# A change to a kernel

A Trainium2 kernel in Tile. Each change is traced through the code before it is run; then its result is given, and at the end why.

## The inputs

From the reference program:

~~~python
kernel_name = 'mk_cond_resid_d1_seqx_r2_bb4d94'
~~~

The reference program's inputs, by name, type and shape:

~~~text
x: float32 [64, 128, 512]
fside_16xSxS_0: float32 [16, 128, 128]
cond_64: float32 [64, 64]
mask_BxS_bk0: bool [64, 128]
L0_cond_g_in: float32 [512]
L0_cond_null_attn_bias: float32 [16]
L0_cond_Wq: float32 [512, 1024]
L0_cond_Wkv: float32 [512, 128]
L0_cond_Wo: float32 [1024, 512]
L0_cond_g_out: float32 [512]
~~~

## The kernel

This version passes the check below. Parts that the changes do not touch are left out, as marked.

~~~python
from contextlib import ExitStack
import concourse.bass as bass
import concourse.tile as tile
from concourse import mybir
from concourse.masks import make_identity
from concourse._compat import with_exitstack
FP = mybir.dt.float32
U8 = mybir.dt.uint8
AF = mybir.ActivationFunctionType
ALU = mybir.AluOpType
AX = mybir.AxisListType
PSUM = bass.MemoryType.PSUM
@with_exitstack
def kernel_body(
    ctx: ExitStack,
    tc: tile.TileContext,
    x: bass.AP,
    attn_bias: bass.AP,
    cond: bass.AP,
    mask: bass.AP,
    g_in: bass.AP,
    null_bias: bass.AP,
# ... lines 23 to 27 left out
):
    nc = tc.nc
    B, N, DIM = x.shape
    H = attn_bias.shape[0]
    DH = w_kv.shape[1] // 2
    P = 128
    KC = DIM // P
    NC = H // 2
    HC = NC // 2
    GB = 4
    NG = B // GB
    TOK = GB * N
    KVN = 2 * DH
    Q = 32
    NQ = P // Q
    NF = NC // 2
    R8 = 2 * NF
    NL = DH
    ROW = 1 + NL + N + 1
    LK, UK = slice(1, 1 + NL), slice(1 + NL, 1 + NL + N)
    assert NQ == GB and NQ == KC
    EPS = 1e-5
    NEG = -1.0e38
    XB = 3
    assert N == P and DH == 64 and TOK == 512
    ctx.enter_context(tc.manual_schedule())
    const = ctx.enter_context(tc.tile_pool(name="const", bufs=1))
    ps_s = ctx.enter_context(tc.tile_pool(name="ps_s", bufs=1, space=PSUM))
    ps_q = ctx.enter_context(tc.tile_pool(name="ps_q", bufs=1, space=PSUM))
    ps_y = ctx.enter_context(tc.tile_pool(name="ps_y", bufs=1, space=PSUM))
    ps_w = ctx.enter_context(tc.tile_pool(name="ps_w", bufs=2, space=PSUM))
    xp = ctx.enter_context(tc.tile_pool(name="xp", bufs=XB))
    rp = ctx.enter_context(tc.tile_pool(name="rp", bufs=2))
    xs, res, m8s = {}, {}, {}
    def load_x(m):
# ... lines 63 to 70 left out
        xs[m] = pool.tile([P, DIM], FP, tag=tag, name=f"x_{m}", **kw)
# ... lines 72 to 78 left out
    def load_res(b):
        if b == B - 1:
            res[b] = hp.tile([P, DIM], FP, tag="y", name=f"res_{b}", bufs=3)
        else:
            pool, tag = (xp, "x") if b >= B - 4 else (rp, "res")
            res[b] = pool.tile([P, DIM], FP, tag=tag, name=f"res_{b}")
        nc.sync.dma_start(out=res[b], in_=x[b])
    gp = ctx.enter_context(tc.tile_pool(name="gp", bufs=2))
    def load_mask(g):
        m8s[g] = gp.tile([P, TOK], U8, tag="m8", name=f"m8_{g}")
        nc.sync.dma_start(
            out=m8s[g],
            in_=mask[g * GB : (g + 1) * GB].rearrange("b n -> (b n)").partition_broadcast(P),
        )
    wq = const.tile([P, KC, H * DH], FP, name="wq")
    gin = const.tile([P, KC], FP, name="gin")
    gin8 = const.tile([P, KC], FP, name="gin8")
    wkv = const.tile([P, KC, KVN], FP, name="wkv")
    nkv = const.tile([P, 1], FP, name="nkv")
    nbp = const.tile([P, R8], FP, name="nbp")
    nv2 = const.tile([P, 1], FP, name="nv2")
    nbh = const.tile([P, H], FP, name="nbh")
    biasp = const.tile([P, R8, ROW], FP, name="biasp")
    later = const.tile([P, ROW], FP, name="later")
    wo = const.tile([P, NC, DIM], FP, name="wo")
    gob = const.tile([P, DIM], FP, name="gob")
    wq_r = w_q.rearrange("(kc p) f -> p kc f", p=P)
    half = slice(0, NF * P), slice(NF * P, NC * P)
    def load_wq(eng, kc, h):
        eng.dma_start(out=wq[:, kc, half[h]], in_=wq_r[:, kc, half[h]])
# ... lines 109 to 122 left out
    def load_second():
        for m in range(XB + 1, 2 * GB):
            load_x(m)
        nc.sync.dma_start(
            out=nkv, in_=cond[0:2].rearrange("r d -> (r d)").unsqueeze(1)
        )
        nc.sync.dma_start(out=nbh, in_=null_bias.partition_broadcast(P))
        load_mask(0)
        for i in range(2):
            load_bias(i)
        load_mask(1)
    def load_null_value():
        for r in range(2):
            nc.sync.dma_start(
                out=nv2[r * DH : (r + 1) * DH, :], in_=cond[1].unsqueeze(1)
            )
    def quad(s):
        return slice(s * Q, (s + 1) * Q)
    def load_bias(i):
        bias_r = attn_bias.rearrange("(u f r) i j -> u r i f j", u=2, r=2)
        for u in range(2):
            rows = quad(2 * i + u)
            for r in range(2):
                rf = slice(r * NF, (r + 1) * NF)
                nc.sync.dma_start(
                    out=biasp[rows, rf, LK], in_=bias_r[u, r, quad(i), :, 0:NL]
                )
                nc.sync.dma_start(
                    out=biasp[rows, rf, UK], in_=bias_r[u, r, quad(NQ - 1 - i)]
                )
# ... lines 153 to 165 left out
    def null_columns():
        for s in range(NQ):
            u = s % 2
            nc.vector.tensor_copy(
                nbp[quad(s)].rearrange("p (r f) -> p r f", r=2),
                nbh[quad(s), u * R8 : (u + 1) * R8].rearrange("p (f r) -> p r f", r=2),
            )
    def null_shift(lo, hi):
        for k in range(lo, hi):
            row = biasp[:, k, 1 : ROW - 1]
            nc.vector.scalar_tensor_tensor(
                row, row, nbp[:, k : k + 1], later[:, 1 : ROW - 1], ALU.subtract, ALU.add
            )
    def load_late():
        nc.sync.dma_start(out=wo, in_=w_o.rearrange("(c p) e -> p c e", p=P))
        nc.sync.dma_start(out=gob, in_=g_out.partition_broadcast(P))
    sp = ctx.enter_context(tc.tile_pool(name="sp", bufs=2))
    bp = ctx.enter_context(tc.tile_pool(name="bp", bufs=2))
    hp = ctx.enter_context(tc.tile_pool(name="hp", bufs=2))
    small = ctx.enter_context(tc.tile_pool(name="small", bufs=4))
    ident = bp.tile([P, P], FP, tag="kept", name="ident", bufs=1)
    make_identity(nc, ident)
    nhalf = const.tile([P, 1], FP, name="nhalf")
# ... lines 189 to 191 left out
    warm = const.tile([P, 1], FP, name="warm")
    nc.scalar.activation(warm, nhalf, AF.Exp)
    mneg = const.tile([P, GB, ROW], FP, name="mneg")
    nc.gpsimd.memset(mneg[:, :, 0 : ROW : ROW - 1], 0.0)
    dp = ctx.enter_context(tc.tile_pool(name="dp", bufs=2, space=bass.MemoryType.DRAM))
    xT, qT, kT, vr = {}, {}, {}, {}
    stats = {}
    def norm_stats(m, power=True):
        st = small.tile([P, 6], FP, tag="st", name=f"st_{m}")
        nc.vector.bn_stats(st, xs[m])
        mv = small.tile([P, 2], FP, tag="mv", name=f"mv_{m}")
        nc.vector.bn_aggr(mv, st)
        rstd = small.tile([P, 1], FP, tag="rstd", name=f"rstd_{m}")
        nc.vector.tensor_scalar(rstd, mv[:, 1:2], EPS, None, ALU.add)
        stats[m] = mv, rstd
        if power:
            norm_pow(m)
    def norm_pow(m):
        rstd = stats[m][1]
        nc.gpsimd.tensor_tensor(rstd, rstd, nhalf, ALU.pow)
    xnmr = {}
    def norm_nmr(m):
        mv, rstd = stats[m]
        nmr = small.tile([P, 1], FP, tag="nmr", name=f"nmr_{m}")
        nc.vector.tensor_scalar(nmr, mv[:, 0:1], rstd, -1.0, ALU.mult, ALU.mult)
        xnmr[m] = nmr
    def norm_apply(m):
        if m >= GB and m not in xnmr:
            norm_nmr(m)
        mv, rstd = stats.pop(m)
        xm = xs[m]
        if m < GB:
            nc.vector.tensor_scalar(
                xm, xm, mv[:, 0:1], rstd, ALU.subtract, ALU.mult
            )
        else:
            nc.scalar.activation(
                xm, xm, AF.Identity, bias=xnmr.pop(m), scale=rstd
            )
    xbs = {}
    def tokens_T(m):
        g, t = divmod(m, GB)
        if g not in xbs:
            xbs[g] = hp.tile([P, NQ, KC, NQ, Q], FP, tag="xb", name=f"xb_{g}", bufs=1)
        nc.vector.transpose(
            xbs[g][:, :, :, t, :].rearrange("p j c q -> p c j q"),
            xs.pop(m).rearrange("p (c j k) -> p c j k", c=KC, k=Q),
        )
    xds = {}
    def tokens_out(g):
        xds[g] = dp.tile([P, NQ, KC * NQ * Q], FP, tag="xd", name=f"xd_{g}")
        nc.sync.dma_start(
            out=xds[g], in_=xbs.pop(g).rearrange("p j c t q -> p j (c t q)")
        )
    def tokens_in(g):
        xT[g] = gp.tile([P, GB, KC, N], FP, tag="xT", name=f"xT_{g}")
        xd = xds.pop(g).rearrange("(i p) j e -> j p i e", p=Q)
        for j in range(NQ):
            nc.sync.dma_start(
                out=xT[g][j * Q : (j + 1) * Q].rearrange("p i c n -> p i (c n)"),
                in_=xd[j],
            )
    def kv_mm(m):
        g, t = divmod(m, GB)
        pkv = ps_w.tile([P, 2 * N], FP, tag="w", name=f"pkv_{m}")
        for kc in range(KC):
            nc.tensor.matmul(
                pkv,
                wkv[:, kc, :],
                xT[g][:, t : t + 2, kc, :],
                start=(kc == 0),
                stop=(kc == KC - 1),
            )
        return pkv
    vts, vds = {}, {}
    def kv_out(m, pkv):
        g, t = divmod(m, GB)
        if t == 0:
            kT[g] = hp.tile([P, NQ, GB, Q], FP, tag="kT", name=f"kT_{g}")
        nc.vector.tensor_scalar(
            kT[g][:, :, t : t + 2, :],
            pkv.rearrange("p (t i q) -> p i t q", t=2, q=Q),
            nkv,
            None,
            ALU.subtract,
        )
    vtile = {}
    def values_T(g):
        vtile[g] = hp.tile([P, NQ, GB, Q], FP, tag="vt", name=f"vt_{g}", bufs=1)
        nc.vector.transpose(vtile[g][DH:], kT[g][DH:])
    def values_send(g):
        if g not in vtile:
            values_T(g)
        vt = vtile.pop(g)
        vds[g] = dp.tile([Q, NQ, GB, 2, Q], FP, tag="vd", name=f"vd_{g}")
        for c in range(2):
            nc.sync.dma_start(
                out=vds[g][:, :, :, c, :], in_=vt[DH + c * Q : DH + (c + 1) * Q]
            )
    def keys_send(g):
        nc.sync.dma_start(out=kT[g][DH:], in_=kT[g][:DH])
    def values_fetch(g):
        vr[g] = hp.tile([P, NQ, GB, DH], FP, tag="vr", name=f"vr_{g}", bufs=1)
        vd = vds.pop(g).rearrange("p j t c d -> p (j t c d)")
        for s in range(NQ):
            nc.sync.dma_start(
                out=vr[g][quad(s)].rearrange("p j t d -> p (j t d)"), in_=vd
            )
    HK, HT, HF = KC // 2, TOK // 2, H * DH // 2
    lo_k, hi_k = slice(0, HK), slice(HK, KC)
    lo_t, hi_t = slice(0, HT), slice(HT, TOK)
    wS = const.tile([P, 3, HK, HF], FP, name="wS")
# ... lines 304 to 308 left out
    GH, FH = GB // 2, NF // 2
    def q_tile(g, fp):
        for h in range(2):
            slot = 2 * fp + h if g % 2 == 0 else fp + 2 * h
            qT[g, fp, h] = gp.tile(
                [P, FH, GH, NQ, 2, Q], FP, tag=f"q{slot}", name=f"qT_{g}_{fp}_{h}", bufs=1
            )
    def q_part(g, c, h):
        f = c % NF
        if (g, f // FH, h) not in qT:
            q_tile(g, f // FH)
        return qT[g, f // FH, h][:, f % FH, :, :, c // NF, :]
    def weight_sum(k):
        o, p, m, op = {
            1: (s1, a21, a22, ALU.add),
            2: (s2, s1, a11, ALU.subtract),
            4: (s4, a12, s2, ALU.subtract),
            3: (s3, a11, a21, ALU.subtract),
        }[k]
        nc.vector.tensor_tensor(o, p, m, op)
    def token_sum(g, k):
        xS[g, k] = gp.tile([P, GB // 2, HK, N], FP, tag=f"xS{k}", name=f"xS{k}_{g}", bufs=1)
        lo, hi = xT[g][:, 0 : GB // 2], xT[g][:, GB // 2 :]
        b11, b12 = lo[:, :, lo_k], hi[:, :, lo_k]
        b21, b22 = lo[:, :, hi_k], hi[:, :, hi_k]
        p, m = {
            1: (b12, b11),
            2: (b22, xS.get((g, 1))),
            3: (b22, b12),
            4: (b21, xS.get((g, 2))),
        }[k]
        nc.gpsimd.tensor_tensor(xS[g, k], p, m, ALU.subtract)
    LEAF = 2
    LEAVES = 2, 4, 3, 1, 5
    wL = const.tile([P, len(LEAVES), 3, FH, P], FP, name="wL")
    xL, xL15, leaves = {}, {}, {}
    def by_block(tag):
        return prod[tag].rearrange("p (t i q) -> p t i q", t=2, i=NQ)
    def leaf_blocks(k):
        w = {1: a11, 2: a12, 3: s4, 4: a22, 5: s1}[k].rearrange("p k (f r m) -> p k r f m", r=2, m=P)
        return w[:, 0, 0], w[:, 1, 0], w[:, 0, 1], w[:, 1, 1]
    def leaf_weights(k, j, on=nc.gpsimd):
        w11, w12, w21, w22 = leaf_blocks(k)
        t1, t2, t4 = (wL[:, LEAVES.index(k), i] for i in range(3))
        o, p, m, op = {
            1: (t1, w21, w22, ALU.add),
            2: (t2, t1, w11, ALU.subtract),
            4: (t4, w12, t2, ALU.subtract),
            3: (w21, w11, w21, ALU.subtract),
        }[j]
        on.tensor_tensor(o, p, m, op)
    def leaf_tokens(g, k):
        b = {
            1: lambda: xT[g][:, 0:GH, lo_k],
            2: lambda: xT[g][:, 0:GH, hi_k],
            3: lambda: xT[g][:, GH:, hi_k],
            4: lambda: xS[g, 4],
            5: lambda: xS[g, 1],
        }[k]()
        return b[:, 0, 0], b[:, 1, 0], b[:, 0, 1], b[:, 1, 1]
    def leaf_sums(g, k, on=nc.gpsimd):
        n = 4 if k == 3 else 3
        if k in (1, 5):
            if g not in xL15:
                xL15[g] = bp.tile([P, 2, 3, N], FP, tag="kept", name=f"xL15_{g}", bufs=1)
            xL[g, k] = xL15[g][:, k // 5]
        else:
            xL[g, k] = gp.tile([P, n, N], FP, tag=f"xL{k}", name=f"xL{k}_{g}", bufs=1)
# ... lines 377 to 381 left out
    def leaf(c, k, stage, on):
# ... lines 383 to 386 left out
        if stage == 0 and on == "T":
            leaves[k] = ps_w.tile([P, 3, N], FP, tag="w", name=f"pl{k}_{g}_{f}")
# ... lines 389 to 396 left out
        def mm(to, w, t, start=False):
            nc.tensor.matmul(to, w, t, start=start, stop=True, skip_group_check=True)
        def onto(o, p):
            nc.vector.tensor_tensor(o, p, o, ALU.add)
        def one(p):
            return p.rearrange("p (i q) -> p i q", i=NQ)
        def two(p):
            return p.rearrange("p a (i q) -> p a i q", i=NQ)
# ... lines 405 to 425 left out
    def product(g, f, k, pool, tag, start=True):
        if start:
            prod[tag] = pool.tile([P, HT], FP, tag=tag, name=f"p{tag}_{g}_{f}_{k}")
# ... lines 429 to 448 left out
    def keep(tag, name):
        if "all" not in kept:
            kept["all"] = bp.tile([P, 3, HT], FP, tag="kept", name="kept", bufs=1)
        kept[name] = kept["all"][:, ("p1", "u2", "u3").index(name)]
        nc.scalar.copy(kept[name], prod[tag])
    chain, turn = {}, {}
    def q_pair(c):
        g, f = divmod(2 * c + 4, GB)
        return g, f // FH, f
    def q_rows(g, fp, u, h):
        return qT[g, fp, h][:, :, :, :, u, :]
    def pair_block(tag):
        return chain[tag].rearrange("p f t (i q) -> p f t i q", i=NQ)
    def split(c, k, stage, on):
# ... lines 463 to 466 left out
        if stage == 0 and on == "T":
            if k == 1:
                q_tile(g, fp)
            chain[tag] = ps_q.tile([P, FH, GH, N], FP, tag=tag, name=f"p{tag}_{g}_{f}_{k}")
            turn[k] = bp.tile([P, 1 + k // 5, N], FP, tag=f"turn{k}", name=f"turn{k}_{g}_{f}", bufs=1)
# ... lines 472 to 478 left out
        def mm(to, w, t, start=False):
            nc.tensor.matmul(to, w, t, start=start, stop=True, skip_group_check=True)
        def add(o, p, m):
            nc.vector.tensor_tensor(o, p, m, ALU.add)
# ... lines 483 to 527 left out
    def pair_copy(c, k):
        g, fp, f = q_pair(c)
        nc.scalar.copy(q_rows(g, fp, k - 6, 7 - k), pair_block("a"))
    def pair_sum(c, u):
        g, fp, f = q_pair(c)
        nc.vector.tensor_tensor(
            q_rows(g, fp, u, 1), pair_block("c"), q_rows(g, fp, u, 1 - u), ALU.add
        )
    def q_out(g, c, toks, tag, name=None):
        o = q_part(g, c, toks.start // HT)
        p = prod[tag].rearrange("p (t i q) -> p t i q", t=2, i=NQ)
        if name is None:
            nc.scalar.copy(o, p)
        else:
            k = kept.pop(name).rearrange("p (t i q) -> p t i q", t=2, i=NQ)
            nc.vector.tensor_tensor(o, p, k, ALU.add)
    S, nmax, rsum = {}, {}, {}
    def mask_neg(g):
        m8 = m8s.pop(g).rearrange("p (t j) -> p t j", t=GB)
        for keys, m in ((LK, m8[:, :, 0:NL]), (UK, m8)):
            nc.vector.tensor_scalar(
                mneg[:, :, keys], m, 0.0, NEG, ALU.is_equal, ALU.mult
            )
    def bias_add(b):
        g, t = divmod(b, GB)
        pool, kw = (hp, dict(tag="xb", bufs=1)) if b == B - 2 else (gp, dict(tag="xT")) if b == B - 1 else (sp, dict(tag="s"))
        S[b] = pool.tile([P, R8, ROW], FP, name=f"s_{b}", **kw)
        nc.gpsimd.tensor_tensor(
            S[b],
            biasp,
            mneg[:, t].unsqueeze(1).broadcast_to([P, R8, ROW]),
            ALU.add,
        )
    KEYS = LK, UK
    WITH_NULL = slice(0, 1 + NL), slice(1 + NL, ROW)
# ... lines 563 to 577 left out
    def scores_upper(b, pool, tags):
        if len(tags) == 1:
            ps = pool.tile([P, 2, NF, N], FP, tag=tags, name=f"ps_{b}_1")
            heads(b, 1, [ps[:, r] for r in range(2)])
            pss[b, 1] = [(slice(0, R8), ps)]
        else:
            ps = [pool.tile([P, NF, N], FP, tag=t, name=f"ps_{b}_1{r}") for r, t in enumerate(tags)]
            heads(b, 1, ps)
            pss[b, 1] = [(slice(r * NF, (r + 1) * NF), ps[r]) for r in range(2)]
    def scores_lower(bs):
        low = [
            ps_q.tile([P, 2, NF, NL], FP, tag="ac"[r], name=f"ps_{bs[0]}_0{r}")
            for r in range(2)
        ]
        for k, b in enumerate(bs):
            heads(b, 0, [low[r][:, k] for r in range(2)])
            pss[b, 0] = [(slice(r * NF, (r + 1) * NF), low[r][:, k]) for r in range(2)]
    pss = {}
    def scores_add(b, hf):
        for ks, ps in pss.pop((b, hf)):
            sv = S[b][:, ks, KEYS[hf]]
            if ks.stop - ks.start == R8:
                sv = sv.rearrange("p (r f) j -> p r f j", r=2)
            nc.vector.tensor_tensor(sv, ps, sv, ALU.add)
    def scores_max(b, hf):
        if b not in nmax:
            nmax[b] = small.tile([P, 2, R8], FP, tag="nmax", name=f"nmax_{b}")
        nc.vector.tensor_reduce(
            nmax[b][:, hf], S[b][:, :, WITH_NULL[hf]], AX.X, ALU.max, negate=True
        )
    def exps(b, hf, lo=0, hi=R8):
        if b not in rsum:
            rsum[b] = small.tile([P, 2, R8], FP, tag="rsum", name=f"rsum_{b}")
        for k in range(lo, hi):
            row = S[b][:, k, WITH_NULL[hf]]
            nc.scalar.activation(
                row,
                row,
                AF.Exp,
                bias=nmax[b][:, hf, k : k + 1],
                accum_out=rsum[b][:, hf, k : k + 1],
            )
    def exps_half(b, hf):
        exps(b, hf)
        rinv(b, hf)
        scale(b, hf)
    rinvs = {}
    def rinv(b, hf):
        rinvs[b, hf] = small.tile([P, R8], FP, tag="rinv", name=f"rinv_{b}_{hf}")
        nc.vector.reciprocal(rinvs[b, hf], rsum[b][:, hf])
    def scale(b, hf):
        sv = S[b][:, :, KEYS[hf]]
        nc.gpsimd.tensor_tensor(
            sv,
            sv,
            rinvs.pop((b, hf)).unsqueeze(2).broadcast_to([P, R8, sv.shape[2]]),
            ALU.mult,
        )
    oT, ys = {}, {}
    sbs = {}
    def blocks_T(b):
        sb = hp.tile([P, 6, R8, Q], FP, tag="sb", name=f"sb_{b}", bufs=2)
        nc.vector.transpose(
            sb.rearrange("p j e q -> p e j q"),
            S[b][:, :, 1 : ROW - 1].rearrange("p e (j k) -> p e j k", k=Q),
        )
        sbs[b] = sb
    pos = {}
    def value_banks(n, last=False):
        def bank(pool, t):
            return pool.tile([P, 2, 2, NF, Q], FP, tag=t, name=f"po{t}_{n}")
        p0, p2 = (bank(ps_q, t) for t in "ac") if last else (bank(ps_y, t) for t in "XY")
        pS = ps_s.tile([P, 2, 2, 2, NF, Q], FP, tag="s", name=f"pos_{n}")
        return p0, pS[:, 0], p2, pS[:, 1]
    def values(bs):
        banks = value_banks(bs[0])
        for k, b in enumerate(bs):
            values_one(b, k, banks)
    def values_one(b, k, banks):
        both, upper = slice(None), slice(1, 2)
        if True:
            g, t = divmod(b, GB)
            sb = sbs.pop(b)
            po = pos[b] = [bank[:, k] for bank in banks]
            def part(s, j, half, start=False):
                slots = slice(j, 2 + j + 1, 2) if half is both else slice(2 + j, 3 + j)
                for r in range(2):
                    rows = slice(r * DH, (r + 1) * DH)
                    nc.tensor.matmul(
                        po[s][rows, half],
                        vr[g][quad(s), j, t, :],
                        sb[quad(s), slots, r * NF : (r + 1) * NF, :],
                        start=start,
                        stop=True,
                        skip_group_check=True,
                        tile_position=(s * Q, r * DH),
                    )
            for n, (i, j, half) in enumerate(
                (
                    (0, 1, upper),
                    (1, 2, upper),
                    (0, 2, upper),
                    (1, 1, both),
                    (0, 3, upper),
                    (1, 0, both),
                    (0, 0, both),
                )
            ):
                for s in (2 * i, 2 * i + 1):
                    part(s, j, half, start=n < 2)
    def values_out(b, ss, dve=False):
        if b not in oT and b < B - 2:
            oT[b] = bp.tile([P, NC, N], FP, tag="oT", name=f"oT_{b}")
        elif b not in oT:
            two = gp.tile([P, 2, NC, N], FP, tag="xT", name=f"oT_{b}")
            oT[B - 2], oT[B - 1] = two[:, 0], two[:, 1]
        for s in ss:
            i, u = divmod(s, 2)
            blocks = slice(i, NQ - i, NQ - 1 - 2 * i)
            o = oT[b][:, u * NF : (u + 1) * NF, :].rearrange(
                "p f (i q) -> p i f q", i=NQ
            )[:, blocks]
            if dve:
                nc.vector.tensor_scalar(o, pos[b][s], nv2, None, ALU.add)
            else:
                nc.scalar.activation(o, pos[b][s], AF.Identity, bias=nv2)
    HE = DIM // 2
    lo_e, hi_e = slice(0, HE), slice(HE, DIM)
    lo_c, hi_c = slice(0, HC), slice(HC, NC)
    wT = const.tile([P, 3, HC, HE], FP, name="wT")
    e11, e12 = wo[:, lo_c, lo_e], wo[:, lo_c, hi_e]
    e21, e22 = wo[:, hi_c, lo_e], wo[:, hi_c, hi_e]
    yS = {}
    def out_weight_sum(k):
        o, p, m = (
            (wT[:, 0], e12, e11),
            (wT[:, 1], e22, wT[:, 0]),
            (e12, e22, e12),
            (wT[:, 2], e21, wT[:, 1]),
        )[k]
        nc.gpsimd.tensor_tensor(o, p, m, ALU.subtract)
    def out_sum(p, k):
        if k == 0:
            yS[p] = bp.tile([P, HC, N], FP, tag="yS", name=f"yS_{p}", bufs=1)
        def part(i, cs):
            return oT[p + i][:, cs]
        o, l, m, op = (
            lambda: (yS[p], part(1, lo_c), part(1, hi_c), ALU.add),
            lambda: (part(0, lo_c), yS[p], part(0, lo_c), ALU.subtract),
            lambda: (part(1, lo_c), part(1, hi_c), part(0, lo_c), ALU.subtract),
            lambda: (part(0, hi_c), part(0, hi_c), part(0, lo_c), ALU.subtract),
        )[k]()
        nc.gpsimd.tensor_tensor(o, l, m, op)
    def out_product(p, k, pool, tag, start=True):
        key = "y" + tag
        if start:
            prod[key] = pool.tile([P, HE], FP, tag=tag, name=f"py{tag}_{p}_{k}")
        h, w = {
            1: lambda: (oT[p][:, lo_c], e11),
            2: lambda: (oT[p][:, hi_c], e21),
            3: lambda: (oT[p][:, hi_c], e22),
            4: lambda: (oT[p + 1][:, hi_c], wT[:, 2]),
            5: lambda: (yS[p], wT[:, 0]),
            6: lambda: (oT[p][:, lo_c], wT[:, 1]),
            7: lambda: (oT[p + 1][:, lo_c], e12),
        }[k]()
        for c in range(HC):
            nc.tensor.matmul(
                prod[key],
                h[:, c, :],
                w[:, c, :],
                start=(start and c == 0),
                stop=(c == HC - 1),
                skip_group_check=not start,
            )
    def out_keep(name, slot, dve):
        kept[name] = bp.tile([P, HE], FP, tag=f"ky{slot}", name=f"k{name}", bufs=1)
        copy_out(kept[name], prod["yX"], dve)
    def y_half(b, e):
        if b not in ys:
            if at_end:
                k = (b - (B - 6)) // 2
                if k not in at_end[0]:
                    at_end[0][k] = gp.tile([P, 2, DIM], FP, tag=f"q{k}", name=f"y_end_{k}", bufs=1)
                ys[b] = at_end[0][k][:, b % 2]
            else:
                ys[b] = hp.tile([P, DIM], FP, tag="y", name=f"y_{b}", bufs=3)
        return ys[b][:, lo_e if e == 0 else hi_e]
    def out_part(b, e, tag, name):
        nc.vector.tensor_tensor(y_half(b, e), prod["y" + tag], kept[name], ALU.add)
    def out_last(b):
        copy_out(y_half(b, 0), prod["yX"], False)
    at_end = []
    def copy_out(o, i, dve):
        (nc.vector.tensor_copy if dve else nc.scalar.copy)(o, i)
    yn, yns = {}, {}
    parts = {}
    def stats_part(b, e):
        if b not in parts:
            parts[b] = small.tile([P, 2, 6], FP, tag="stp", name=f"stp_{b}", bufs=2)
        nc.vector.bn_stats(parts[b][:, e], y_half(b, e))
    def pair_stats(b):
        if b in parts:
            st = parts.pop(b)
        else:
            st = small.tile([P, 6], FP, tag="st", name=f"sto_{b}")
            nc.vector.bn_stats(st, ys[b])
        mv = small.tile([P, 2], FP, tag="mvo", name=f"mvo_{b}")
        nc.vector.bn_aggr(mv, st)
        rstd = small.tile([P, 1], FP, tag="rstdo", name=f"rstdo_{b}")
        nc.vector.tensor_scalar(rstd, mv[:, 1:2], EPS, None, ALU.add)
        yn[b] = mv, rstd
    def pair_pow(b):
        nc.gpsimd.tensor_tensor(yn[b][1], yn[b][1], nhalf, ALU.pow)
    nmrs = {}
    def pair_nmr(b):
        mv, rstd = yn.pop(b)
        nmr = small.tile([P, 1], FP, tag="nmro", name=f"nmro_{b}")
        nc.vector.tensor_scalar(nmr, mv[:, 0:1], rstd, -1.0, ALU.mult, ALU.mult)
        nmrs[b] = nmr, rstd
    def pair_norm(b):
        nmr, rstd = nmrs.pop(b)
        if b // 2 not in yns:
            yns[b // 2] = ps_s.tile([P, 2, DIM], FP, tag="s", name=f"yn_{b}")
        yn[b] = yns[b // 2][:, b % 2]
        nc.scalar.activation(yn[b], ys[b], AF.Identity, bias=nmr, scale=rstd)
    gain = [gob]
    y_mid = {}
    def gain_copy():
        gain[0] = ps_q.tile([P, DIM], FP, tag="a", name="gain")
        nc.scalar.copy(gain[0], gob)
    def pair_center(b):
        mv, rstd = yn[b]
        if b < B - 6:
            o = ys[b]
        else:
            if b // 2 not in yns:
                yns[b // 2] = ps_s.tile([P, 2, DIM], FP, tag="s", name=f"yc_{b}")
            o = y_mid[b] = yns[b // 2][:, b % 2]
        nc.vector.scalar_tensor_tensor(
            o, ys[b], mv[:, 0:1], gain[0], ALU.subtract, ALU.mult
        )
    def pair_scale(b):
        mv, rstd = yn.pop(b)
        nc.vector.scalar_tensor_tensor(
            ys[b], y_mid.pop(b, ys[b]), rstd, res.pop(b), ALU.mult, ALU.add
        )
    def pair_gain(b):
        nc.vector.tensor_tensor(yn[b], yn[b], gob, ALU.mult)
    def pair_residual(b):
        nc.vector.tensor_tensor(ys[b], yn.pop(b), res.pop(b), ALU.add)
    def store(b):
        nc.sync.dma_start(out=out[b], in_=ys.pop(b))
    def weights_q(kc, h):
        w = wq[:, kc, half[h]]
        nc.vector.tensor_scalar(w, w, gin8[:, kc : kc + 1], None, ALU.mult)
    def weights_kv():
        nc.vector.tensor_tensor(
            wkv, wkv, gin.unsqueeze(2).broadcast_to([P, KC, KVN]), ALU.mult
        )
    def out_mm(p, k):
        if k in (1, 6, 7) or (k == 4 and not at_end):
            out_product(p, k, ps_y, "X", start=k == 1)
        elif k == 5 or (k == 3 and not at_end):
            out_product(p, k, ps_y, "Y", start=k == 5)
        else:
            out_product(p, k, ps_w, "w")
    def out_copy(p, k, dve=False):
        if k == 4:
            out_last(p + 1)
        else:
            out_keep({1: "yp1", 6: "yu2", 7: "yu3"}[k], 2 if k == 6 else 1, dve)
    def out_add(p, k):
        if k == 2:
            out_part(p, 0, "w", "yp1")
        elif k == 7:
            out_part(p + 1, 1, "Y", "yu3")
        else:
            out_part(p, 1, "Y", "yu2")
    def region_mm(c):
        b0, b1, n0, n1 = (2 * c + i for i in range(4))
        if n0 < B:
            scores_upper(n0, ps_s, "s")
            scores_lower((n0, n1))
            scores_upper(n1, ps_w, "ww")
        if 0 <= b0 < B:
            values((b0, b1))
    EVEN = (
        ("mask_load",),
        ("vout", 1, 2),
        ("split", 1, 0),
        ("vout", 1, 3),
        ("vout", 0, 1),
        ("stats", 0),
        ("split", 5, 0),
        ("vout", 0, 3),
        ("tsum", 4),
        ("scopy", 1, 0),
        ("vout", 1, 1),
        ("kv",),
        ("smax", 0, 0),
        ("vout", 0, 0),
        ("vout", 1, 0),
        ("pow", 0),
        ("sadd", 1, 0),
        ("scopy", 5, 0),
        ("vfetch",),
        ("smax", 0, 1),
        ("vout", 0, 2),
        ("osum", 0),
        ("exps", 0, 0, 6, 8),
        ("mneg",),
        ("split", 1, 1),
        ("out", 1),
        ("scopy", 1, 1),
        ("nmr", 0),
        ("exps", 0, 1, 2, 4),
        ("lsum", 2),
        ("sadd", 1, 1),
        ("sadd", 5, 0),
        ("exps", 0, 0, 2, 4),
        ("stats", 1),
        ("split", 1, 2),
        ("out", 5),
        ("scopy", 1, 2),
        ("kvout",),
        ("norm", 0),
        ("pow", 1),
        ("sadd", 1, 2),
        ("smax", 1, 1),
        ("lsum", 3),
        ("exps", 0, 1, 4, 6),
        ("split", 1, 3),
        ("exps", 0, 1, 6, 8),
        ("out", 2),
        ("nstats", 0),
        ("okeep", 1),
        ("osum", 1),
        ("scopy", 1, 3),
        ("smax", 1, 0),
        ("exps", 0, 1, 0, 2),
        ("gain", 0),
        ("leaf", 2, 0),
        ("split", 5, 1),
        ("npow", 0),
        ("prod", 6),
        ("ladd", 2, 0),
        ("scopy", 5, 1),
        ("oadd", 2),
        ("exps", 1, 0, 0, 2),
        ("tsum", 3),
        ("nmr", 1),
        ("nnmr", 0),
        ("rinv", 0, 1),
        ("resid", 0),
        ("napply", 0),
        ("nstats", 1),
        ("store", 0),
        ("scale", 0, 1),
        ("leaf", 2, 1),
        ("pcopy", 6),
        ("xload", 2),
        ("exps", 0, 0, 4, 6),
        ("split", 5, 2),
        ("ladd", 2, 1),
        ("leaf", 3, 0),
        ("out", 6),
        ("scopy", 5, 2),
        ("exps", 0, 0, 0, 2),
        ("sadd", 5, 2),
        ("osum", 2),
        ("norm", 1),
        ("rinv", 0, 0),
        ("ladd", 3, 0),
        ("tokT", 0),
        ("leaf", 2, 2),
        ("exps", 1, 1, 2, 4),
        ("npow", 1),
        ("gain", 1),
        ("align",),
        ("split", 5, 3),
        ("lsum", 4),
        ("okeep", 6),
        ("prod", 7),
        ("ladd", 2, 2),
        ("exps", 1, 1, 6, 8),
        ("resid", 1),
        ("exps", 1, 0, 4, 6),
        ("store", 1),
        ("scale", 0, 0),
        ("xload", 3),
        ("leaf", 2, 3),
        ("pcopy", 7),
        ("leaf", 3, 1),
        ("ladd", 2, 3),
        ("qsum", 0),
        ("exps", 1, 1, 0, 2),
        ("osum", 3),
        ("leaf", 4, 0),
        ("out", 7),
        ("qsum", 1),
        ("exps", 1, 1, 4, 6),
        ("ladd", 3, 1),
        ("res", 1),
        ("exps", 1, 0, 2, 4),
        ("ladd", 4, 0),
        ("nnmr", 1),
        ("rinv", 1, 1),
        ("blocksT", 0),
        ("leaf", 3, 2),
# ... lines 988 to 1027 left out
    ODD = (
# ... lines 1029 to 1191 left out
    def products(name, *args):
        if name == "leaf":
            return (1, 3, 2, 1)[args[1]]
        if name == "split":
            return ((4, 1, 1, 1), (3, 1, 1, 2))[args[0] // 5][args[1]]
        return {"out": 4, "kv": 4, "prod": 4}.get(name, 0)
# ... lines 1198 to 1203 left out
        def when(on, fn):
            return fn if on else lambda *a: None
# ... lines 1206 to 1258 left out
        def sends():
            if even and send < NG:
                values_send(send)
                keys_send(send)
# ... lines 1263 to 1267 left out
    def keep_busy(k):
        pb = ps_s.tile([P, P], FP, tag="s", name="busy")
        for _ in range(k):
            nc.tensor.matmul(pb, ident, ident, start=True, stop=True)
# ... lines 1272 to 1274 left out
    FRONT = (
# ... lines 1276 to 1544 left out
        ("smax", 3, 1),
        ("exps", 3, 0, 6, 8),
        ("pow", 12),
        ("vout", 0, 1),
        ("q", 1, 7, 0),
        ("exps", 2, 0, 2, 4),
        ("osum", 0, 1),
        ("out", 0, 2),
        ("qk", 1, 7, 0),
        ("ocopy", 0, 1),
        ("qo", 1, 7, 0),
        ("exps", 3, 0, 0, 2),
        ("osum", 0, 2),
        ("mneg", 1),
        ("exps", 2, 0, 0, 2),
        ("xload", 14),
        ("q", 1, 3, 0),
        ("osum", 0, 3),
        ("exps", 2, 0, 4, 6),
        ("q", 1, 4, 0),
        ("exps", 3, 1, 0, 2),
        ("qo", 1, 3, 0),
        ("rinv", 2, 0),
        ("scale", 2, 0),
        ("q", 1, 5, 1),
        ("qc", 1, 4, 0),
        ("exps", 3, 1, 6, 8),
        ("q", 1, 1, 1),
        ("lw", 5, 3),
        ("blocksT", 2),
        ("exps", 3, 0, 4, 6),
        ("tsum", 2, 1),
        ("align", 98),
        ("out", 0, 6),
        ("exps", 3, 1, 2, 4),
        ("qk", 1, 1, 1),
        ("stats", 13),
        ("exps", 3, 1, 4, 6),
        ("lw", 1, 3),
        ("q", 1, 6, 1),
        ("bias", 4),
        ("rinv", 3, 1),
        ("out", 0, 5),
        ("qk", 1, 6, 1),
        ("ocopy", 0, 6),
        ("exps", 3, 0, 2, 4),
        ("rinv", 3, 0),
        ("q", 1, 7, 1),
        ("out", 0, 7),
        ("scale", 3, 1),
        ("qk", 1, 7, 1),
        ("qo", 1, 7, 1),
        ("oadd", 0, 2),
        ("qo", 1, 2, 1),
        ("q", 1, 3, 1),
        ("pow", 13),
        ("ocopy", 0, 7),
        ("oadd", 0, 7),
        ("scale", 3, 0),
        ("kv", 8),
        ("nmr", 13),
        ("tsum", 2, 2),
        ("blocksT", 3),
        ("out", 0, 3),
        ("lw", 3, 3),
        ("bias", 5),
        ("out", 0, 4),
        ("oadd", 0, 3),
        ("kvc", 8),
        ("qo", 1, 3, 1),
        ("nmr", 12),
        ("apply", 12),
        ("q", 1, 4, 1),
        ("lw", 4, 3),
        ("qc", 1, 4, 1),
        ("ocopy", 0, 4),
        ("region", 1),
        ("apply", 13),
        ("lsum", 2, 1),
        ("addS", 4, 1),
        ("addS", 5, 0),
        ("lsum", 2, 5),
        ("addS", 4, 0),
        ("tokT", 13),
        ("addS", 5, 1),
        ("tokT", 12),
        ("xload", 15),
        ("res", 1),
        ("res", 0),
    )
    TAIL = (
        ("res", 61),
        ("res", 60),
        ("smax", 60, 0),
        ("lower", 62, 63),
        ("vout", 58, 3),
        ("vfetch", 15),
        ("voutV", 59, 0),
        ("vout", 58, 1),
        ("upper", 62, "ww"),
        ("voutV", 58, 2),
        ("exps", 60, 0, 2, 4),
        ("bias", 63),
        ("voutV", 59, 1),
        ("exps", 60, 0, 0, 2),
        ("voutV", 58, 0),
        ("smax", 60, 1),
        ("res", 63),
        ("exps", 60, 0, 4, 6),
        ("out", 58, 1),
        ("res", 58),
        ("exps", 60, 0, 6, 8),
        ("res", 59),
        ("voutV", 59, 3),
        ("voutV", 59, 2),
        ("exps", 60, 1, 4, 6),
        ("addS", 62, 1),
        ("upper", 63, "s"),
        ("osum", 58, 0),
        ("exps", 60, 1, 0, 2),
        ("exps", 60, 1, 6, 8),
        ("ocopyV", 58, 1),
        ("out", 58, 2),
        ("rinv", 60, 0),
        ("smax", 61, 0),
        ("osum", 58, 1),
        ("exps", 60, 1, 2, 4),
        ("smax", 61, 1),
        ("exps", 61, 0, 6, 8),
        ("scale", 60, 0),
        ("out", 58, 5),
        ("smax", 62, 1),
        ("exps", 61, 0, 0, 2),
        ("osum", 58, 3),
        ("exps", 61, 0, 2, 4),
        ("addS", 62, 0),
        ("exps", 61, 0, 4, 6),
        ("out", 58, 6),
        ("rinv", 60, 1),
        ("osum", 58, 2),
        ("addS", 63, 0),
        ("exps", 62, 1, 2, 4),
        ("oadd", 58, 2),
        ("exps", 61, 1, 0, 2),
        ("rinv", 61, 0),
        ("addS", 63, 1),
        ("scale", 60, 1),
        ("out", 58, 3),
        ("exps", 61, 1, 2, 4),
        ("ocopyV", 58, 6),
        ("exps", 61, 1, 6, 8),
        ("smax", 62, 0),
        ("out", 58, 7),
        ("scale", 61, 0),
        ("blocksT", 60),
        ("exps", 61, 1, 4, 6),
        ("exps", 62, 0, 6, 8),
        ("exps", 62, 1, 4, 5),
        ("rinv", 61, 1),
        ("oadd", 58, 3),
        ("exps", 62, 1, 7, 8),
        ("value", 60, 0, 60),
        ("scale", 61, 1),
        ("ocopyV", 58, 7),
        ("exps", 62, 1, 5, 7),
        ("oadd3", 58, 3),
        ("pstats", 57),
        ("exps", 62, 1, 0, 2),
        ("out", 58, 4),
        ("vout", 60, 2),
        ("rinv", 62, 1),
        ("oadd", 58, 7),
        ("vout", 60, 0),
        ("scale", 62, 1),
        ("blocksT", 61),
        ("vout", 60, 1),
        ("exps", 62, 0, 0, 2),
        ("out", 60, 1),
        ("vout", 60, 3),
        ("exps", 62, 0, 4, 6),
        ("smax", 63, 1),
        ("exps", 62, 0, 2, 4),
        ("value", 61, 1, 60),
        ("olast", 58, 4),
        ("exps", 63, 1, 6, 8),
        ("rinv", 62, 0),
        ("smax", 63, 0),
        ("scale", 62, 0),
        ("vout", 61, 2),
        ("out", 60, 2),
        ("voutV", 61, 3),
        ("vout", 61, 0),
        ("voutV", 61, 1),
        ("exps", 63, 1, 4, 6),
        ("blocksT", 62),
        ("osum", 60, 0),
        ("exps", 63, 1, 2, 4),
        ("out", 60, 4),
        ("exps", 63, 1, 0, 2),
        ("osum", 60, 1),
        ("center", 57),
        ("exps", 63, 0, 4, 6),
        ("rinv", 63, 1),
        ("pstats", 56),
        ("value", 62, 0, 62),
        ("ocopy", 60, 1),
        ("scale", 63, 1),
        ("exps", 63, 0, 2, 4),
        ("center", 56),
        ("exps", 63, 0, 0, 2),
        ("out", 60, 6),
        ("voutV", 62, 2),
        ("exps", 63, 0, 6, 8),
        ("pstats", 59),
        ("osum", 60, 2),
        ("rinv", 63, 0),
        ("voutV", 62, 0),
        ("out", 60, 5),
        ("scale", 63, 0),
        ("ocopy", 60, 6),
        ("pstats", 58),
        ("vout", 62, 1),
        ("vout", 62, 3),
        ("ppow", 56),
        ("blocksT", 63),
        ("osum", 60, 3),
        ("out", 60, 7),
        ("ppow", 59),
        ("oadd", 60, 2),
        ("oadd", 60, 3),
        ("ppow", 57),
        ("value", 63, 1, 62),
        ("ocopyV", 60, 7),
        ("ppow", 58),
        ("pscale", 56),
        ("oadd", 60, 7),
        ("out", 62, 1),
        ("olast", 60, 4),
        ("vout", 63, 3),
        ("pscale", 57),
        ("vout", 63, 0),
        ("vout", 63, 2),
        ("pstats", 61),
        ("vout", 63, 1),
        ("gain",),
        ("out", 60, 3),
        ("osum", 62, 0),
        ("ocopy", 62, 1),
        ("center", 58),
        ("center", 59),
        ("osum", 62, 1),
        ("out", 62, 2),
        ("oadd3", 60, 3),
        ("pscale", 58),
        ("osum", 62, 2),
        ("pscale", 59),
        ("store", 58),
        ("out", 62, 6),
        ("res", 62),
        ("pstats", 60),
        ("osum", 62, 3),
        ("store", 59),
        ("center", 61),
        ("out", 62, 5),
        ("ppow", 61),
        ("oadd", 62, 2),
        ("ocopy", 62, 6),
        ("ppow", 60),
        ("pscale", 61),
        ("center", 60),
        ("out", 62, 3),
        ("oadd", 62, 3),
        ("pscale", 60),
        ("store", 60),
        ("out", 62, 7),
        ("oadd3", 62, 3),
        ("store", 61),
        ("part", 62, 0),
        ("part", 62, 1),
        ("pstats", 62),
        ("center", 62),
        ("out", 62, 4),
        ("ppow", 62),
        ("ocopy", 62, 7),
        ("oadd", 62, 7),
        ("pscale", 62),
        ("part", 63, 1),
        ("store", 62),
        ("olast", 62, 4),
        ("store", 57),
        ("part", 63, 0),
        ("store", 56),
        ("pstats", 63),
        ("center", 63),
        ("ppow", 63),
        ("pscale", 63),
        ("store", 63),
    )
    pq, pk, pt = {}, {}, {}
    banks = {}
    def q_half_mm(c, h):
        tag = "XY"[c % 2] if h else "ac"[c % 2]
        pq[c, h] = (ps_y if h else ps_q).tile([P, HT], FP, tag=tag, name=f"pq_{c}_{h}")
        two = slice(2 * h, 2 * h + 2)
        for kc in (2, 0, 3, 1):
            nc.tensor.matmul(
                pq[c, h],
                wq[:, kc, c * P : (c + 1) * P],
                xT[0][:, two, kc, :],
                start=(kc == 2),
                stop=(kc == 1),
            )
    def q_half_out(c, h):
        nc.scalar.copy(
            q_part(0, c, h),
            pq[c, h].rearrange("p (t i q) -> p t i q", t=2, i=NQ),
        )
    def q_mm(c, k, h):
        g, f = divmod(2 * c + 4 + h, GB)
        pool, tag = (ps_w, "w") if k == 2 else (ps_q, "c") if k in (3, 5) else (ps_q, "a")
        product(g, f, k, pool, tag, start=k in (1, 2, 5))
        if k == 2:
            pt[c, h] = prod["w"]
    def q_keep(c, k, h):
        keep("a", {1: "p1", 6: "u2", 7: "u3"}[k])
    def q_add(c, k, h):
        g, f = divmod(2 * c + 4 + h, GB)
        if k == 2:
            prod["w"] = pt.pop((c, h))
            q_out(g, f, lo_t, "w", "p1")
        else:
            q_out(g, f + HC * (k == 7), hi_t, "c", {7: "u3", 3: "u2"}[k])
    def q_copy(c, k, h):
        g, f = divmod(2 * c + 4 + h, GB)
        q_out(g, HC + f, lo_t, "a")
    def kv_step(m):
        pk[m] = kv_mm(m)
    def tokens_transpose(m):
        g, t = divmod(m, GB)
        if g not in xT:
            xT[g] = gp.tile([P, GB, KC, N], FP, tag="xT", name=f"xT_{g}")
        xh = xs.pop(m)
        pt[m] = ps_w.tile([P, KC, P], FP, tag="w", name=f"pxT_{m}")
        for kc in range(KC):
            nc.tensor.transpose(pt[m][:, kc, :], xh[:, kc * P : (kc + 1) * P], ident)
    def tokens_copy(m):
        g, t = divmod(m, GB)
        nc.scalar.copy(xT[g][:, t], pt.pop(m))
    def out_last_mm(p, k):
        out_mm(p, k)
        if k in (2, 3, 4):
            pt["y", p, k] = prod["yw"]
    def out_last_add(p, k):
        if k in (2, 3, 4):
            prod["yw"] = pt.pop(("y", p, k))
        if k == 4:
            out_part(p + 1, 0, "w", "yu3")
        elif k == 3:
            o = y_half(p, 1)
            nc.vector.tensor_tensor(o, prod["yw"], o, ALU.add)
        else:
            out_add(p, k)
    def value_step(b, k, n):
        if n not in banks:
            banks[n] = value_banks(n, True)
        values_one(b, k, banks[n])
    def out_step(p, k):
        (out_last_mm if at_end else out_mm)(p, k)
    act = {
        "stats": lambda m: norm_stats(m, False),
        "pow": norm_pow,
        "nmr": norm_nmr,
        "apply": norm_apply,
        "xTt": tokens_transpose,
        "xTc": tokens_copy,
        "tokT": tokens_T,
        "tok_out": tokens_out,
        "tok_in": tokens_in,
        "wq": weights_q,
        "wkv": weights_kv,
        "wsum": weight_sum,
        "lw": leaf_weights,
        "ows": out_weight_sum,
        "tsum": token_sum,
        "lsum": leaf_sums,
        "busy": keep_busy,
        "causal": causal,
        "nullc": null_columns,
        "nulls": null_shift,
        "mneg": mask_neg,
        "bias": bias_add,
        "qh": q_half_mm,
        "qhc": q_half_out,
        "q": q_mm,
        "qk": q_keep,
        "qo": q_add,
        "qc": q_copy,
        "kv": kv_step,
        "kvc": lambda m: kv_out(m, pk.pop(m)),
        "vT": values_T,
        "vsend": values_send,
        "ksend": keys_send,
        "vfetch": values_fetch,
        "region": region_mm,
        "lower": lambda *bs: scores_lower(bs),
        "upper": lambda b, tags: scores_upper(b, ps_s if tags == "s" else ps_w, tags),
        "addS": scores_add,
        "smax": scores_max,
        "exps": exps,
        "rinv": rinv,
        "scale": scale,
        "blocksT": blocks_T,
        "value": value_step,
        "vout": lambda b, s: values_out(b, (s,)),
        "voutV": lambda b, s: values_out(b, (s,), True),
        "osum": out_sum,
        "out": out_step,
        "ocopy": lambda p, k: out_copy(p, k),
        "ocopyV": lambda p, k: out_copy(p, k, True),
        "oadd": lambda p, k: (out_add if not at_end or k == 7 or (k == 3) else out_last_add)(p, k),
        "oadd3": out_last_add,
        "olast": out_last_add,
        "part": stats_part,
        "pstats": pair_stats,
        "ppow": pair_pow,
        "center": pair_center,
        "pscale": pair_scale,
        "gain": gain_copy,
        "xload": load_x,
        "mask": load_mask,
        "late": load_late,
        "nullv": load_null_value,
        "res": load_res,
        "store": store,
        "align": lambda offset: nc.tensor.addr_align(256, offset=offset, max_nops=16),
    }
    for name, *args in FRONT:
        act[name](*args)
    for c in range(LEAF, B // 2 - 2):
        cycle(c)
    at_end.append({})
    for name, *args in TAIL:
        act[name](*args)
_INS = [
    "x",
    "fside_16xSxS_0",
    "cond_64",
    "mask_BxS_bk0",
    "L0_cond_g_in",
    "L0_cond_null_attn_bias",
    "L0_cond_Wq",
# ... lines 1996 to 1999 left out
_OUTS = [((64, 128, 512), "float32")]
def kernel(**inputs):
# ... lines 2002 to 2008 left out
    for name in _INS:
        a = _np.ascontiguousarray(inputs[name])
        arrays[f"in_{name}_dram"] = a
        args.append(nc.dram_tensor(f"in_{name}_dram", a.shape, _mybir.dt.from_np(a.dtype), kind="ExternalInput").ap())
    for i, (shape, dtype) in enumerate(_OUTS):
        dt = _mybir.dt.from_np(_np.dtype(dtype))
        args.append(nc.dram_tensor(f"out_{i}_dram", shape, dt, kind="ExternalOutput").ap())
# ... lines 2016 to 2021 left out
~~~

## The check

Each version is built for the chip and then run in the instruction-level simulator with its race detector on. The run must end, and the outputs must be finite and agree with the reference within bounds. A version can fail by a data race, a semaphore race, a deadlock, NaN or inf, wrong values, a read of memory that it has not written, or a refusal by the build. The simulator fills memory that was never written with NaN and refuses most reads of bytes that still belong to an earlier tile. Tile gives a tile its slot at its first write; tiles of one tag take their slots in the order in which the code first writes them, while other ready work may be reordered; a deadlock over slots is found when the kernel is built.

## Change 1, to the kernel above

~~~diff
--- before.py
+++ after.py
@@ -1742,7 +1742,6 @@
         ("out", 60, 4),
         ("exps", 63, 1, 0, 2),
         ("osum", 60, 1),
-        ("center", 57),
         ("exps", 63, 0, 4, 6),
         ("rinv", 63, 1),
         ("pstats", 56),
@@ -1750,15 +1749,14 @@
         ("ocopy", 60, 1),
         ("scale", 63, 1),
         ("exps", 63, 0, 2, 4),
-        ("center", 56),
         ("exps", 63, 0, 0, 2),
         ("out", 60, 6),
-        ("voutV", 62, 2),
+        ("vout", 62, 2),
         ("exps", 63, 0, 6, 8),
         ("pstats", 59),
         ("osum", 60, 2),
         ("rinv", 63, 0),
-        ("voutV", 62, 0),
+        ("vout", 62, 0),
         ("out", 60, 5),
         ("scale", 63, 0),
         ("ocopy", 60, 6),
@@ -1774,14 +1772,12 @@
         ("oadd", 60, 3),
         ("ppow", 57),
         ("value", 63, 1, 62),
-        ("ocopyV", 60, 7),
+        ("ocopy", 60, 7),
         ("ppow", 58),
-        ("pscale", 56),
         ("oadd", 60, 7),
         ("out", 62, 1),
         ("olast", 60, 4),
         ("vout", 63, 3),
-        ("pscale", 57),
         ("vout", 63, 0),
         ("vout", 63, 2),
         ("pstats", 61),
@@ -1792,6 +1788,10 @@
         ("ocopy", 62, 1),
         ("center", 58),
         ("center", 59),
+        ("center", 57),
+        ("center", 56),
+        ("pscale", 56),
+        ("pscale", 57),
         ("osum", 62, 1),
         ("out", 62, 2),
         ("oadd3", 60, 3),
~~~

### Trace

1. The diff, hunk by hunk.
 - Hunk 1 removes `("center", 57)` after `("osum", 60, 1)`.
 - Hunk 2 removes `("center", 56)` and turns `voutV 62,2` and `voutV 62,0` into `vout` (DVE to ACT; PSUM `pos[62][s]` read, `oT[62]` written).
 - Hunk 3 turns `ocopyV 60,7` into `ocopy` (ACT reads `prod["yX"]`, writes `kept["yu3"]`) and removes `pscale 56` and `pscale 57`.
 - Hunk 4 puts `center 57`, `center 56`, `pscale 56`, `pscale 57` after `center 59`, which follows `gain`.

2. What does `center` do for 56 and 57? `if b < B - 6: o = ys[b]`, with B = 64 (the output is 64x128x512), so the limit is 58. Both stay in place in `ys[b]`; neither touches `yns` or `ps_s`. For 58 and 59 the target is `yns[29]`, tag "s" of `ps_s`.

3. `center` reads `gain[0]`. Formerly 56 and 57 ran before `("gain",)` and read `gob` in SBUF; now they read the PSUM tile `gain`, ps_q tag "a", [128, 512] fp32 = 2 KiB, one bank. Operands of `scalar_tensor_tensor`: `ys[b]` SBUF, `mv[:, 0:1]` an SBUF pointer scalar, `gain[0]` PSUM. The Trainium skill's PSUM page allows a VectorE instruction at most one PSUM tensor input; here there is exactly one. `center 58` already has that form. The output is SBUF fp32. Legal.

4. Does the gain tile stay live? ps_q tag "a" has bufs=1. `value_banks(62, True)` took "a" and "c" at `value 62,0,62`. `gain_copy` allocates "a" after `vout 63,1`, the last `vout`. Later takers of ps_q "a" in TAIL: no `value` or `lower` follows, and `out_mm` uses ps_y and ps_w. `center 63` still reads gain near the end. The moved reads therefore fall inside its life.

5. Statistics order. `center 57` needs `yn[57]` from `pstats 57` and reads only `mv`; `pscale` pops `yn` after `ppow`. New order: `pstats 57`, `pstats 56`, `ppow 56`, `ppow 57`, then center and pscale. Every key exists when used, and `center` precedes `pscale` for both rows.

6. Do small slots run out now that yn[56] and yn[57] live longer? Tags "mvo" and "rstdo" have bufs=4. pstats order: 57, 56, 59, 58, 61, 60, 62, 63. The fifth, `pstats 61`, stands before `gain` and before the moved centers. Its `mvo_61` needs a free slot of the tag; the last reader of `mvo_57` is `center 57`, formerly earlier; now `center 57` comes after `pstats 61` in the code. Likewise `rstdo_61` needs a free slot of its tag; the last reader of `rstdo_57` is `pscale 57`, formerly right before `vout 63,0` and thus before `pstats 61`.

7. Could a different allocation count save it? `pair_stats` allocates `small.tile([P, 2], FP, tag="mvo", ...)` with no bufs, and the pool is `tc.tile_pool(name="small", bufs=4)`. The holders when `pstats 61` comes are 57, 56, 59, 58: exactly four, none released, since `center 58`, `center 59` and their `pscale` also come later. In the old order 57 and 56 were both finished by `pscale 57`, ahead of `pstats 61`, leaving two free.

8. Does the fifth first write then block? `bn_aggr(mv_61)` on the vector queue waits for the release of any one of the four holders, and each release depends on that row's `center`, a later vector instruction. `ctx.enter_context(tc.manual_schedule())` means the written order is kept. VectorE is strict FIFO, so all four `center` instructions stand behind the waiting `bn_aggr`: a cycle. Would reordering free it? Even if ready work could move ahead, `center 57` reads `gain[0]`, written by `nc.scalar.copy` after `vout 63,1`, which does not depend on pstats 61; a free scheduler could break the cycle. Manual scheduling by name denies that; its body is not printed.

9. The sto tag: `st` also has four slots, but its reader `bn_aggr` is immediate, so only `bn_aggr` into `mv_61` blocks.

10. The remaining places. `ocopy 60,7` on ACT: `out_copy` gives `out_keep("yu3", 1, False)`; `prod["yX"]` is read by `nc.scalar.copy`, before `out 62,1` retakes "X"; legal. `vout 62,2` and `62,0`: ACT Identity with `bias=nv2`, the same form as `vout 62,1`. The res tiles of 56 and 57 merely live longer: `res 62` comes after the moved `pscale`. `ys[56]` and `ys[57]` are tag "y" bufs=3, with res_63 the third; stores stay late.

11. Weighing: one fault, the four-slot "mvo" ring met by a fifth first write while every holder's last reader is still ahead on the same vector queue. It arises at build time on the written order, before any simulation. Forecast: a slot deadlock.

Verdict before the run: it deadlocks (chance of passing: 4 in 100).

### Result

The version deadlocked.

~~~text
DeadlockException: Deadlock detected!
Tile res_58_13477 (needed by I-13478, InstDMACopy from kernel.py::85) is waiting for a slot of tag 'res' of pool 'rp' (bufs=2); all of that tag's slots are held by res_56_13387, res_57_13385.
Tile mvo_61_13869 (needed by I-13870, InstBNStatsAggregate from kernel.py::786) is waiting for a slot of tag 'mvo' of pool 'small' (bufs=4); all of that tag's slots are held by mvo_56_13737, mvo_57_13634, mvo_58_13807, mvo_59_13789.
Tile pyw_62_3_13932 (needed by I-13933, InstMatmult from kernel.py::745) is waiting for a slot of tag 'w' of pool 'ps_w' (bufs=2); all of that tag's slots are held by pyw_60_3_13876, pyw_62_2_13893.
If the tiles on a line above must be live at the same time, raise bufs= for their tag or give some of them another tag.
  line 2016, in kernel: with _tile.TileContext(nc) as tc:
~~~

## Trying a fix

Steps 6 to 8 found it: `mvo_61_13869` waits on tag `mvo` (bufs=4), held by 56 to 59, ahead of `center 57` on VectorE. The `res_58` and `pyw_62_3` lines follow from it. Moving `pstats 61` behind `pscale 57` frees both `mvo` and `rstdo` slots without more SBUF.

~~~diff
--- before.py
+++ after.py
@@ -1781,5 +1781,4 @@
         ("vout", 63, 0),
         ("vout", 63, 2),
-        ("pstats", 61),
         ("vout", 63, 1),
         ("gain",),
@@ -1793,4 +1792,5 @@
         ("pscale", 56),
         ("pscale", 57),
+        ("pstats", 61),
         ("osum", 62, 1),
         ("out", 62, 2),
~~~

At the moved `pstats 61`, rows 56 and 57 have finished with `mvo` and `rstdo`, leaving two slots for 61 and 60; rows 58 and 59 end before `pstats 62`. Both halves of `ys[61]` are already written, and `center 61` still comes later. `pscale 56` and `pscale 57` also free the `res` slots. No space is added. The remaining risk is a second wait hidden in left-out lines, which seems small. Chance of passing: 93 in 100.

The patched version passed the check.

The build now finds a slot for every tile and the outputs agree with the reference; the patched version was not run on a chip. The patch cures the fault for the check and keeps every line of the change. It gives up the early place of `pstats 61`: those VectorE instructions now stand behind the centers that wait for `gain`. One move serves both `mvo` and `rstdo`, and no run tested either tag alone.

## Why change 1 failed

The rule, from the code and the message: when all of a tag's slots are held, at least one holder must be able to finish its last use without waiting, through dependences or through in-order queues, for the tag's next first write. Here all four holders still had their `center` on VectorE behind that first write. Before the change, `center 57`, `center 56` and their `pscale` lines preceded `pstats 61`, so two slots were free there, although `center 58` and `center 59` already came later.

On a chip. The build stops while the instructions are being ordered, so no program exists and nothing reaches a chip.

The trace in hindsight. Steps 6 to 8 decided it and hold: the order of the `pstats` lines, the four holders, and `center 57` behind `pstats 61`.

Step 10 left a gap. It closed the res tiles with "`res 62` comes after the moved `pscale`", but `res_62` comes from `xp`. The next takers in `rp` are `res_58` and `res_59`, written earlier. That wait also existed before the change and ended once `pscale` ran; it still stands in the patched version, which passes, so it was not a fault of its own.

Step 8 rested on the meaning of `manual_schedule`, whose body is not printed; both results agree with written order.

To carry over. When a change moves the last readers of rotating tiles later in a hand-ordered list, count the live tiles of each tag at every first write in between, and compare with `bufs`; here five against four. A count above `bufs` is a deadlock only if no holder can be released without that first write. `res_58` in `rp` also exceeds its two slots in the list, but in the passing versions it only waits for a `pscale` that does not depend on it.
